# A change to a kernel

A Trainium2 kernel in raw Bass. Each change is traced through the code before it is run; then its result is given, and at the end why.

## The inputs

The reference program's inputs, by name, type and shape:

~~~text
L0_attn_x: float32 [16, 512, 128]
L0_attn_context: float32 [2, 256, 128]
L0_attn_Wqkvu: float32 [512, 128]
L0_attn_bqkvu: float32 [512]
L0_attn_Wout: float32 [128, 128]
L0_attn_bout: float32 [128]
L0_attn_theta: float32 [16, 1, 8]
L0_attn_ln_w: float32 [128]
L0_attn_ln_b: float32 [128]
L0_ffn_gate_weight: float32 [16, 128]
L0_ffn_We_gate: float32 [16, 128, 64]
L0_ffn_We_up: float32 [16, 128, 64]
L0_ffn_We_down: float32 [16, 64, 128]
L0_ffn_Ws_gate: float32 [128, 128]
L0_ffn_Ws_up: float32 [128, 128]
L0_ffn_Ws_down: float32 [128, 128]
L1_attn_ln_scale: float32 [128]
L1_attn_ln_bias: float32 [128]
L1_attn_wq: float32 [128, 128]
L1_attn_wk: float32 [128, 128]
L1_attn_wv: float32 [128, 128]
L1_ffn_w1: float32 [128, 512]
L1_ffn_b1: float32 [512]
L1_ffn_w2: float32 [512, 128]
L1_ffn_b2: float32 [128]
~~~

## The kernel

This version passes the check below. Parts that the changes do not touch are left out, as marked.

~~~python
from contextlib import ExitStack
import numpy as np
import concourse.bass as bass
from concourse import mybir
F32 = mybir.dt.float32
F32R = mybir.dt.float32r
ALU = mybir.AluOpType
ACT = mybir.ActivationFunctionType
AX = mybir.AxisListType
P = 128
NB = 16
N = 512
T = N // P
D = 128
H, DH = 16, 8
E = 16
I_E = 64
TE = E * I_E // P
NT = TE + 1
FT = 4
GRP = 4
HG = H // GRP
EPS = 1e-5
EPS_IN = 1e-6
SM_SCALE = float(D) ** -0.5
BIG_ROUND = 12582912.0
TWO_PI = (6.28125, 0.0019350051879882812, 3.020991e-07)
PI_32 = 3.1415925
class Signal:
    def __init__(self, sem, per, pre=0):
        self.sem, self.per, self.pre = sem, per, pre
    def at(self, i, n):
        return i * self.per + (self.pre + n)
class Chain:
    def __init__(self, eng, sem, per):
        self.eng, self.sem, self.per = eng, sem, per
        self.base, self.n = 0, 0
    def enter(self, turn):
        self.outside = self.base + self.n
        self.base, self.n = turn * self.per + self.outside, 0
    def leave(self, turns):
        assert self.n == self.per, f"chain: {self.n} steps in a turn, {self.per} declared"
        self.base, self.n = self.outside + turns * self.per, 0
    def step(self, ins):
        ins.then_inc(self.sem, 1)
        self.n += 1
    def settle(self):
        self.eng.wait_ge(self.sem, self.base + self.n)
MAX_ROW = 3 * DH
MOE, ATT, MLP = "moe", "att", "mlp"
SLOTS = [(MOE, 0), (MOE, 1), (ATT, 0), (ATT, 1), (MOE, 0), (MOE, 1), (MLP, 0), (MLP, 1)]
NS = len(SLOTS)
TILES = {MOE: NT, ATT: 0, MLP: FT}
def before(q, weight):
    return sum(weight[SLOTS[s % NS][0]] for s in range(q))
G_W = {MOE: NT, ATT: 0, MLP: FT}
U_W = {MOE: NT, ATT: 0, MLP: 0}
C_W = {MOE: TE, ATT: 0, MLP: 0}
D_W = {MOE: NT, ATT: 1, MLP: FT}
M_W = {MOE: 1, ATT: 0, MLP: 0}
A_W = {MOE: 0, ATT: 1, MLP: 0}
N_MOE, N_ATT = before(NS, M_W), before(NS, A_W)
DVE_STEPS = NS + 21 * N_MOE + 4 * N_ATT
POOL_STEPS = NS + 3 * N_ATT
def build_front(nc, weights, x_dram, mid_dram, ident_dram, turns):
    w = weights
    with ExitStack() as ctx:
        def sb(name, shape, dt=F32):
            return ctx.enter_context(nc.sbuf_tensor(name, shape, dt))
        def ps(name, shape):
            return ctx.enter_context(nc.psum_tensor(name, shape, F32))
        def sig(name, per, pre=0):
            return Signal(ctx.enter_context(nc.semaphore(name)), per, pre)
# ... lines 74 to 116 left out
        G = [ps(f"G{k}", [P, T, P]) for k in range(2)]
        U = [ps(f"U{k}", [P, T, P]) for k in range(2)]
        C = ps("C", [P, T, P])
        Y = ps("Y", [P, T, P])
        Z = ps("Z", [P, T, P])
        L = ps("L", [P, T, P])
        KVU = [G[1], U[0], U[1], C]
# ... lines 124 to 163 left out
        dve_own = ctx.enter_context(nc.semaphore("dve_own"))
        pool_own = ctx.enter_context(nc.semaphore("pool_own"))
# ... lines 166 to 173 left out
            def store(i):
                for p in range(2):
                    sp.wait_ge(res_done.sem, res_done.at(i, NS - 2 + p + 1))
                    sp.dma_start(md[i * 2 + p], xw[p][:]).then_inc(stored[p].sem, 16)
# ... lines 178 to 192 left out
            def rsqrt(out, tmp, mean_var, i, ready, n, done):
                pool.wait_ge(ready.sem, ready.at(i, n + 1))
                own.step(nc.gpsimd.tensor_tensor(tmp[:], mean_var[:, :, 1], w["eps"][:], ALU.add))
                own.settle()
                nc.gpsimd.tensor_tensor(out[:], tmp[:], w["minus_half"][:], ALU.pow).then_inc(done.sem, 1)
            def prep(q, i):
                rsqrt(rstd, vpe, mv, i, mv_ready, q, rstd_ready)
# ... lines 200 to 224 left out
            def split_high(q, i):
                act.wait_ge(zT_ready.sem, zT_ready.at(i, q + 1))
                nc.scalar.activation(xh[q % 2][:], Z[:], ACT.Copy).then_inc(xh_ready.sem, 1)
            def logits_half(q, i):
                if SLOTS[q % NS][0] == MOE:
                    u = before(q, M_W)
                    act.wait_ge(logits_ready.sem, logits_ready.at(i, u + 1))
                    nc.scalar.activation(lb[:], L[:, :, E:2 * E], ACT.Copy).then_inc(lb_ready.sem, 1)
            def scores(q, i):
                if SLOTS[q % NS][0] == MOE:
                    u = before(q, M_W)
                    act.wait_ge(lg_ready.sem, lg_ready.at(i, u + 1))
                    nc.scalar.activation(en[:], lg[:], ACT.Exp, scale=-1.0).then_inc(score_ready.sem, 1)
# ... lines 238 to 284 left out
            def step(ins):
                own.step(ins)
            def source(q):
                return xin[q % NS] if q % NS < 2 else xw[q % 2]
            def wait_source(q, i):
                if q % NS < 2:
                    p = q % NS
                    dve.wait_ge(x_loaded[p].sem, x_loaded[p].at(i, 16 * (1 + q // NS)))
                else:
                    dve.wait_ge(res_done.sem, res_done.at(i, q - 1))
            def mean_var(src, st, m):
                for t in range(T):
                    ins = nc.vector.bn_stats(st[:, t], src[:, t])
                step(ins)
            def aggregate(st, m, done):
                own.settle()
                nc.vector.memset(nudge[:], 0.0)
                for t in range(T):
                    ins = nc.vector.bn_aggr(m[:, t], st[:, t])
                ins.then_inc(done.sem, 1)
            def prep_stats(q, i):
                wait_source(q, i)
                mean_var(source(q), stats, mv)
            def prep_aggregate(q, i):
                aggregate(stats, mv, mv_ready)
            def prep_normalise(q, i):
                dve.wait_ge(rstd_ready.sem, rstd_ready.at(i, q + 1))
                for t in range(T):
                    ins = nc.vector.tensor_scalar(z[:, t], source(q)[:, t], mv[:, t, 0:1], rstd[:, t:t + 1],
                                                  ALU.subtract, ALU.mult)
                ins.then_inc(z_ready.sem, 1)
            def prep_split_low(q, i):
                dve.wait_ge(xh_ready.sem, xh_ready.at(i, q + 1))
                nc.vector.tensor_tensor(xl[q % 2][:], Z[:], xh[q % 2][:], ALU.subtract).then_inc(xl_ready.sem, 1)
            def prep_logits(q, i):
                if SLOTS[q % NS][0] == MOE:
                    u = before(q, M_W)
                    dve.wait_ge(lb_ready.sem, lb_ready.at(i, u + 1))
                    nc.vector.tensor_tensor(lg[:], L[:, :, 0:E], lb[:], ALU.add).then_inc(lg_ready.sem, 1)
            def wide(t):
                return t[:].broadcast_to([P, T, E])
            def pick(values, best, mask, pos):
                step(nc.vector.tensor_reduce(best[:], values[:], AX.X, ALU.max))
                own.settle()
                step(nc.vector.tensor_tensor(hit[:], values[:], wide(best), ALU.is_equal))
                own.settle()
                step(nc.vector.tensor_tensor(hit[:], hit[:], w["ramp"][:], ALU.mult))
                own.settle()
                step(nc.vector.tensor_reduce(pos[:], hit[:], AX.X, ALU.max))
                own.settle()
                step(nc.vector.tensor_tensor(mask[:], hit[:], wide(pos), ALU.is_equal))
            def prep_top1(q, i):
                if SLOTS[q % NS][0] == MOE:
                    u = before(q, M_W)
                    dve.wait_ge(score_ready.sem, score_ready.at(i, u + 1))
                    step(nc.vector.tensor_scalar(en[:], en[:], 1.0, None, ALU.add))
                    own.settle()
                    step(nc.vector.reciprocal(sc[:], en[:]))
                    own.settle()
                    pick(sc, m1, first, r1)
            def prep_top2(q, i):
                if SLOTS[q % NS][0] == MOE:
                    own.settle()
                    step(nc.vector.scalar_tensor_tensor(out=rest[:], in0=first[:], scalar=-2.0, in1=sc[:],
                                                        op0=ALU.mult, op1=ALU.add))
                    own.settle()
                    pick(rest, m1, second, r1)
# ... lines 352 to 469 left out
        def _(pe):
            def flat(t):
                return t[:].rearrange("p a b -> p (a b)")
            def transposes(q, i):
                pe.wait_ge(z_ready.sem, z_ready.at(i, q + 1))
                for t in range(T):
                    mm = pe.transpose(Z[:, t], z[:, t], w["ident"][:])
                mm.then_inc(zT_ready.sem, 1)
            def logits(q, i):
                if SLOTS[q % NS][0] == MOE:
                    pe.wait_ge(xl_ready.sem, xl_ready.at(i, q + 1))
                    for t in range(T):
                        pe.matmul(L[:, t, 0:2 * E], xh[q % 2][:, t], w["router"][:], start=True, stop=False,
                                  skip_group_check=True)
                        mm = pe.matmul(L[:, t, 0:2 * E], xl[q % 2][:, t], w["router"][:], start=False, stop=True,
                                       skip_group_check=True)
                    mm.then_inc(logits_ready.sem, 1)
            def product(bank, wh, wl, q):
                a, b = flat(xh[q % 2]), flat(xl[q % 2])
                pe.matmul(flat(bank), wh, a, start=True, stop=False)
                pe.matmul(flat(bank), wl, a, start=False, stop=False)
                return pe.matmul(flat(bank), wh, b, start=False, stop=True)
            def down(hid, wd, first, i, q):
                if first:
                    pe.wait_ge(res_done.sem, res_done.at(i, q))
                for t in range(T):
                    mm = pe.matmul(Y[:, t], hid[:, t], wd, start=(first and t == 0), stop=True,
                                   skip_group_check=True)
                mm.then_inc(down_done.sem, 1)
            transposes(0, 0)
            logits(0, 0)
            with pe.Fori(0, turns) as i:
                for q, (kind, p) in enumerate(SLOTS):
                    g0, u0, c0 = (before(q, x) for x in (G_W, U_W, C_W))
                    pe.wait_ge(xl_ready.sem, xl_ready.at(i, q + 1))
                    if kind == MOE:
                        u = before(q, M_W)
                        def dowN_MOE(n):
                            if n == 0:
                                pe.wait_ge(up_used.sem, up_used.at(i, u0 + 1))
                            else:
                                pe.wait_ge(h_ready.sem, h_ready.at(i, c0 + n))
                            down(h[n % 3], w["wd"][:, n], n == 0, i, q)
                        for n in range(NT):
# ... lines 514 to 524 left out
                            if n >= 1:
# ... lines 526 to 528 left out
                                pe.matmul(flat(C), w["pairs"][:, n - 1], flat(cT[u % 2]), start=True,
                                          stop=True).then_inc(weight_ready.sem, 1)
                            if n == 4:
                                transposes(q + 1, i)
# ... lines 533 to 535 left out
                    elif kind == ATT:
                        a = before(q, A_W)
                        product(G[0], w["wqh"][:], w["wql"][:], q).then_inc(q_mm.sem, 1)
                        for t in range(T):
                            o = flat(KVU[t])[:, 0:3 * D]
                            pe.matmul(o, xh[q % 2][:, t], w["wkvuh"][:], start=True, stop=False)
                            pe.matmul(o, xh[q % 2][:, t], w["wkvul"][:], start=False, stop=False)
                            pe.matmul(o, xl[q % 2][:, t], w["wkvuh"][:], start=False, stop=True).then_inc(kvu_mm.sem, 1)
                        pe.wait_ge(qa_ready.sem, qa_ready.at(i, a + 1))
                        pe.wait_ge(kc_ready.sem, kc_ready.at(i, a + 1))
                        for c in range(2):
                            for t in range(T):
                                mm = pe.matmul(G[0][:, c], kc[:, c, t], kvu[:, t, D:2 * D], start=(t == 0),
                                               stop=(t == T - 1), skip_group_check=True)
                        mm.then_inc(kv_mm.sem, 1)
                        transposes(q + 1, i)
                        pe.wait_ge(qc_ready.sem, qc_ready.at(i, a + 1))
                        pe.wait_ge(kvm_ready.sem, kvm_ready.at(i, a + 1))
                        for t in range(T):
                            for c in range(2):
                                mm = pe.matmul(G[1][:, t], qc[:, c, t], kvm[:, c], start=(c == 0), stop=(c == 1),
                                               skip_group_check=True)
                        mm.then_inc(o_mm.sem, 1)
                        logits(q + 1, i)
                        pe.wait_ge(og_ready.sem, og_ready.at(i, a + 1))
                        for t in range(T):
                            mm = pe.transpose(U[0][:, t], og[:, t], w["ident"][:])
                        mm.then_inc(oT_mm.sem, 1)
                        pe.wait_ge(oT_ready.sem, oT_ready.at(i, a + 1))
                        down(oT, w["wout"][:], True, i, q)
                    else:
                        for n in range(FT):
# ... lines 568 to 573 left out
                            if n == 2:
                                transposes(q + 1, i)
                        pe.wait_ge(act_done.sem, act_done.at(i, g0 + FT))
                        down(h[(FT - 1) % 3], w["w2"][:, FT - 1], False, i, q)
                        logits(q + 1, i)
SCHEDULE = [
    [("qk", 0, 6)], [("ot", -1, 3), ("qk", 0, 7)], [], [("nm", 0, 1)],
    [("ft", -1, 0)], [("ot", 0, 0), ("g", -1, 0)], [("g", -1, 1), ("g", -1, 2)], [("nm", 0, 2), ("xt", 1, 0)],
    [("g", -1, 3), ("qk", 1, 0)], [("ot", 0, 1), ("qk", 1, 1)], [("y", -1, 0)], [("nm", 0, 3), ("qk", 1, 2)],
    [("qk", 1, 3), ("v", 1, 0)], [("ot", 0, 2), ("qk", 1, 4)], [("qk", 1, 5)], [("nm", 1, 0)]]
SMALL = sum(SCHEDULE, [])
STEPS = GRP * T
AHEAD = 5
UNITS = STEPS * HG
BACK_DVE = 2 * (3 + GRP)
BACK_POOL = 2 * 4
def build_back(nc, weights, mid_dram, out_dram, batches):
    w = weights
    with ExitStack() as ctx:
        def sb(name, shape, dt=F32):
            return ctx.enter_context(nc.sbuf_tensor("b_" + name, shape, dt))
        def ps(name, shape=(P, T, P)):
            return ctx.enter_context(nc.psum_tensor("b_" + name, list(shape), F32))
        def sig(name, per):
            return Signal(ctx.enter_context(nc.semaphore("b_" + name)), per)
# ... lines 599 to 601 left out
        xx = [sb(f"xx{p}", [P, T, D]) for p in range(2)]
# ... lines 603 to 605 left out
        qt = [sb(f"qt{g}", [P, T, P], F32R) for g in range(GRP)]
        kt_ = [sb(f"kt{g}", [P, T, P], F32R) for g in range(GRP)]
        kz = [sb(f"kz{g}", [P, HG, T, P], F32R) for g in range(GRP)]
        qm = [sb(f"qm{k}", [P, T, P], F32R) for k in range(2)]
        nm = [sb(f"nm{k}", [P, T, P]) for k in range(2)]
        va = [sb(f"va{p}", [P, T, H, 32]) for p in range(2)]
        pr = [sb(f"pr{k}", [P, HG, N]) for k in range(2)]
        oTs = [sb(f"oTs{k}", [P, T, P]) for k in range(2)]
        rden = sb("rden", [P, T, HG, 1])
        osum = sb("osum", [P, T, D])
        xf = sb("xf", [P, T, D])
# ... lines 617 to 620 left out
        hid = [sb(f"hid{n}", [P, T, P]) for n in range(FT)]
        res = [sb(f"res{p}", [P, T, D]) for p in range(2)]
        nudge = sb("nudge", [P, 1])
        norm = {k: (sb(f"st{k}", [P, T, 6]), sb(f"mv{k}", [P, T, 2]), sb(f"ve{k}", [P, T]), sb(f"rs{k}", [P, T]))
                for k in ("1", "2", "f")}
        ST = [ps(f"ST{k}") for k in range(3)]
        MX = [ps(f"MX{k}") for k in range(2)]
        PV = ps("PV")
        M = [ps(f"M{k}") for k in range(2)]
        loaded = [sig(f"loaded{p}", 16) for p in range(2)]
# ... lines 631 to 635 left out
        zf_ready = sig("zf_ready", 1)
        xn_ready = sig("xn_ready", 1)
        xx_ready = sig("xx_ready", 1)
        xfb_ready = sig("xfb_ready", 1)
        xf_ready = sig("xf_ready", 1)
# ... lines 641 to 644 left out
        cleared = ctx.enter_context(nc.semaphore("b_cleared"))
        scores_mm = sig("scores_mm", UNITS)
        exp_done = sig("exp_done", UNITS)
# ... lines 648 to 650 left out
        max_done = sig("max_done", UNITS)
        per = {"qk": 2 * GRP, "ot": GRP, "nm": GRP, "ft": 1, "g": FT, "y": 1, "xt": 1, "v": 1}
        made = {k: sig(f"made_{k}", n) for k, n in per.items()}
        used = {k: sig(f"used_{k}", n) for k, n in per.items()}
        dve_own = ctx.enter_context(nc.semaphore("b_dve_own"))
        pool_own = ctx.enter_context(nc.semaphore("b_pool_own"))
        md = mid_dram.rearrange("b (p t) d -> b p t d", p=P)
        od = out_dram.rearrange("b (p t) d -> b p t d", p=P)
        class Batch:
            def __init__(self, turn, off):
                self.turn, self.off = turn, off
                self.parity = off % 2
                known = isinstance(turn, int)
                self.exists = not known or 0 <= 2 * turn + off < batches
            def __add__(self, k):
                return Batch(self.turn, self.off + k)
            @property
            def number(self):
                return self.turn * 2 + self.off
            def at(self, signal, n):
                return self.turn * (2 * signal.per) + (self.off * signal.per + n)
            def at_own(self, signal, n):
                return self.turn * signal.per + ((self.off - self.parity) // 2 * signal.per + n)
        def bank_of(name, n):
            return M[[(a, c) for a, _, c in SMALL].index((name, n)) % 2]
        def program(eng, batch_steps, chain=None):
            for off in (-1, 0, 1):
                batch_steps(Batch(0, off))
            last = batches // 2 - 1
            if last > 1:
                with eng.Fori(1, last) as i:
                    if chain:
                        chain.enter(i - 1)
                    batch_steps(Batch(i, 0))
                    batch_steps(Batch(i, 1))
                    if chain:
                        chain.leave(last - 1)
            for off in (0, 1, 2):
                batch_steps(Batch(last, off))
        block = ctx.enter_context(nc.Block())
        @block.sync
        def _(sp):
            def spread_keys(B, g):
                if not B.exists:
                    return
                sp.wait_ge(used["qk"].sem, B.at(used["qk"], 2 * g + 1))
                if isinstance(B.turn, int) and B.number == 0:
                    sp.wait_ge(cleared, g + 1)
                else:
                    sp.wait_ge(scores_mm.sem, (B + -1).at(scores_mm, (g + 1) * T * HG))
                for j in range(HG):
                    rows = slice(32 * j, 32 * j + 32)
                    sp.dma_start(kz[g][rows, j].bitcast(F32), kt_[g][rows].bitcast(F32)).then_inc(spread[g].sem, 16)
            def batch_steps(B):
                nxt, prv = B + 1, B + -1
                if nxt.exists:
                    p = nxt.parity
                    if not isinstance(nxt.turn, int) or nxt.number >= 2:
                        sp.wait_ge(xx_ready.sem, B.at(xx_ready, 0))
                    sp.dma_start(x[p][:], md[nxt.number]).then_inc(loaded[p].sem, 16)
                spread_keys(B, GRP - 1)
                spread_keys(nxt, 0)
                if prv.exists:
                    p = prv.parity
                    sp.wait_ge(used["y"].sem, prv.at(used["y"], 1))
                    sp.dma_start(od[prv.number], res[p][:]).then_inc(stored[p].sem, 16)
                for g in range(1, GRP - 1):
                    spread_keys(nxt, g)
            program(sp, batch_steps)
            for p in range(2):
                sp.wait_ge(stored[p].sem, 16 * (batches // 2))
        @block.gpsimd
        def _(pool):
            own = Chain(pool, pool_own, BACK_POOL)
            def rsqrt(k, B, eps):
                _, mv, ve, rs = norm[k]
                pool.wait_ge(mv_ready[k].sem, B.at(mv_ready[k], 1))
                own.step(nc.gpsimd.tensor_tensor(ve[:], mv[:, :, 1], w[eps][:], ALU.add))
                own.settle()
                nc.gpsimd.tensor_tensor(rs[:], ve[:], w["minus_half"][:], ALU.pow).then_inc(rs_ready[k].sem, 1)
            def batch_steps(B):
                nxt, prv = B + 1, B + -1
                if nxt.exists:
                    rsqrt("1", nxt, "eps")
                    rsqrt("2", nxt, "eps_in")
                if prv.exists:
                    rsqrt("f", prv, "eps")
                if nxt.exists:
                    pool.wait_ge(z2_ready.sem, nxt.at(z2_ready, 1))
                    own.step(nc.gpsimd.tensor_tensor(xn[:], z[:], w["lns"][:], ALU.mult))
                    own.settle()
                    nc.gpsimd.tensor_tensor(xn[:], xn[:], w["lnsb"][:], ALU.add).then_inc(xn_ready.sem, 1)
                    pool.wait_ge(xn_ready.sem, nxt.at(xn_ready, 1))
                    nc.gpsimd.tensor_tensor(xx[nxt.parity][:], x[nxt.parity][:], xn[:],
                                            ALU.add).then_inc(xx_ready.sem, 1)
                if prv.exists:
                    nc.gpsimd.tensor_tensor(xfb[:], xf[:], w["b2h"][:], ALU.add).then_inc(xfb_ready.sem, 1)
            for g in range(GRP):
                nc.gpsimd.memset(kz[g][:].bitcast(F32), 0.0).then_inc(cleared, 1)
            for p in range(2):
                own.step(nc.gpsimd.memset(va[p][:], 0.0))
# ... lines 752 to 756 left out
        def _(act):
            def small(B, name, n):
                if not B.exists:
                    return
                p = B.parity
                act.wait_ge(made[name].sem, B.at(made[name], n + 1))
                m = bank_of(name, n)
                if name == "qk":
                    if not isinstance(B.turn, int) or B.number * 2 * GRP + n >= 2:
                        act.wait_ge(used["qk"].sem, B.at(used["qk"], n - 1))
                    if n % 2 == 1:
                        ins = nc.scalar.activation(part[0][:], m[:], ACT.Copy, scale=w["keep"][:, 0:1])
                    else:
                        ins = nc.scalar.activation(part[1][:], m[:], ACT.Identity, scale=w["keep"][:, 2:3],
                                                   bias=w["keep"][:, 4:5])
                    ins.then_inc(part_ready.sem, 1)
                elif name == "xt":
                    nc.scalar.activation(xh[p][:], m[:], ACT.Copy).then_inc(xh_ready.sem, 1)
                elif name == "ft":
                    nc.scalar.activation(fh[:], m[:], ACT.Copy).then_inc(fh_ready.sem, 1)
                elif name == "v":
                    nc.scalar.activation(va[p][:, :, :, 0:DH], m[:].rearrange("p t (h e) -> p t h e", h=H),
                                         ACT.Copy).then_inc(used["v"].sem, 1)
                elif name == "g":
                    nc.scalar.activation(hid[n][:], m[:], ACT.Relu, bias=w["b1"][:, n:n + 1]).then_inc(used["g"].sem, 1)
            def weights_out(B, g):
                if B.exists:
                    act.wait_ge(pv_mm.sem, B.at(pv_mm, T * (g + 1)))
                    nc.scalar.activation(oTs[g % 2][:], PV[:], ACT.Copy).then_inc(pv_out.sem, 1)
            def batch_steps(B):
                nxt, prv = B + 1, B + -1
                for k in range(STEPS):
                    for j in range(HG):
                        if B.exists:
                            u = k * HG + j
                            act.wait_ge(scores_mm.sem, B.at(scores_mm, u + 1))
                            if j == 0 and (k >= 2 or not isinstance(B.turn, int) or B.number > 0):
                                act.wait_ge(pv_mm.sem, B.at(pv_mm, k - 1))
                            nc.scalar.activation(pr[k % 2][:, j], ST[u % 3][:].rearrange("p a b -> p (a b)"),
                                                 ACT.Exp, scale=SM_SCALE).then_inc(exp_done.sem, 1)
                        if j == 1 and k % T == 0:
                            if k == 0:
                                weights_out(prv, GRP - 1)
                            else:
                                weights_out(B, k // T - 1)
                        if j == 1:
                            for name, rel, n in SCHEDULE[k]:
                                if name not in ("ot", "nm", "y"):
                                    small(B + rel, name, n)
            program(act, batch_steps)
        @block.vector
        def _(dve):
            own = Chain(dve, dve_own, BACK_DVE)
            def stats(k, src):
                st, mv, _, _ = norm[k]
                for t in range(T):
                    ins = nc.vector.bn_stats(st[:, t], src[:, t])
                own.step(ins)
                own.settle()
                nc.vector.memset(nudge[:], 0.0)
                for t in range(T):
                    ins = nc.vector.bn_aggr(mv[:, t], st[:, t])
                ins.then_inc(mv_ready[k].sem, 1)
            def normalise(k, out, src, B, done):
                _, mv, _, rs = norm[k]
                dve.wait_ge(rs_ready[k].sem, B.at(rs_ready[k], 1))
                for t in range(T):
                    ins = nc.vector.tensor_scalar(out[:, t], src[:, t], mv[:, t, 0:1], rs[:, t:t + 1],
                                                  ALU.subtract, ALU.mult)
                ins.then_inc(done.sem, 1)
            def small(B, name, n):
                if not B.exists:
                    return
                p = B.parity
                m = bank_of(name, n)
                if name == "qk":
                    dve.wait_ge(part_ready.sem, B.at(part_ready, n + 1))
                    out, c = (kt_ if n % 2 == 0 else qt)[n // 2], 3 if n % 2 == 0 else 1
                    if n % 2 == 0 and (not isinstance(B.turn, int) or B.number > 0):
                        dve.wait_ge(spread[n // 2].sem, B.at(spread[n // 2], 0))
                    nc.vector.scalar_tensor_tensor(out=out[:], in0=m[:], scalar=w["keep"][:, c:c + 1],
                                                   in1=part[1 - n % 2][:], op0=ALU.mult,
                                                   op1=ALU.add).then_inc(used["qk"].sem, 1)
                elif name == "xt":
                    dve.wait_ge(xh_ready.sem, B.at(xh_ready, 1))
                    nc.vector.tensor_tensor(xl[p][:], m[:], xh[p][:], ALU.subtract).then_inc(used["xt"].sem, 1)
                elif name == "ft":
                    dve.wait_ge(fh_ready.sem, B.at(fh_ready, 1))
                    nc.vector.tensor_tensor(fl[:], m[:], fh[:], ALU.subtract).then_inc(used["ft"].sem, 1)
                elif name == "nm":
                    dve.wait_ge(made["nm"].sem, B.at(made["nm"], n + 1))
                    nc.vector.tensor_tensor(qm[n % 2][:], qt[n][:], m[:], ALU.subtract).then_inc(used["nm"].sem, 1)
                elif name == "ot":
                    dve.wait_ge(made["ot"].sem, B.at(made["ot"], n + 1))
                    if n > 0 or not isinstance(B.turn, int) or B.number > 0:
                        dve.wait_ge(used["ot"].sem, B.at(used["ot"], n))
                    o = m[:].rearrange("p t (j r) -> p t j r", j=HG)
                    own.step(nc.vector.reciprocal(rden[:], o[:, :, :, DH:DH + 1]))
                    own.settle()
                    for t in range(T):
                        ins = nc.vector.tensor_tensor(
                            osum[:, t, n * HG * DH:(n + 1) * HG * DH].rearrange("p (j e) -> p j e", j=HG),
                            o[:, t, :, 0:DH], rden[:, t].broadcast_to([P, HG, DH]), ALU.mult)
                    ins.then_inc(used["ot"].sem, 1)
                elif name == "y":
                    dve.wait_ge(made["y"].sem, B.at(made["y"], 1))
                    dve.wait_ge(xfb_ready.sem, B.at(xfb_ready, 1))
                    if not isinstance(B.turn, int) or B.number >= 2:
                        dve.wait_ge(stored[p].sem, B.at_own(stored[p], 0))
                    nc.vector.scalar_tensor_tensor(out=res[p][:], in0=m[:], scalar=0.5, in1=xfb[:], op0=ALU.mult,
                                                   op1=ALU.add).then_inc(used["y"].sem, 1)
            def side(B, k):
                nxt, prv = B + 1, B + -1
                if k == 0 and nxt.exists:
                    p = nxt.parity
                    dve.wait_ge(loaded[p].sem, nxt.at_own(loaded[p], 16))
                    stats("1", x[p])
                if k == 1 and nxt.exists:
                    normalise("1", z, x[nxt.parity], nxt, z1_ready)
                if k == 2 and nxt.exists:
                    dve.wait_ge(z1_ready.sem, nxt.at(z1_ready, 1))
                    stats("2", z)
                if k == 2 and prv.exists:
                    dve.wait_ge(used["ot"].sem, prv.at(used["ot"], GRP))
                    dve.wait_ge(xx_ready.sem, prv.at(xx_ready, 1))
                    if not isinstance(prv.turn, int) or prv.number >= 1:
                        dve.wait_ge(xfb_ready.sem, prv.at(xfb_ready, 0))
                    nc.vector.tensor_tensor(xf[:], osum[:], xx[prv.parity][:], ALU.add).then_inc(xf_ready.sem, 1)
                    dve.wait_ge(xf_ready.sem, prv.at(xf_ready, 1))
                    stats("f", xf)
                if k == 3 and nxt.exists:
                    normalise("2", z, z, nxt, z2_ready)
                if k == 3 and prv.exists:
                    normalise("f", zf, xf, prv, zf_ready)
            def maximum(B, u):
                g, j, t = u // (HG * T), u // T % HG, u % T
                dve.wait_ge(first_mm.sem, B.at(first_mm, u + 1))
                c = 32 * j + MAX_ROW
                nc.vector.tensor_reduce(nm[g % 2][:, t, c:c + 1], MX[u % 2][:].rearrange("p a b -> p (a b)"), AX.X,
                                        ALU.max).then_inc(max_done.sem, 1)
            def batch_steps(B):
                for k in range(STEPS):
                    C, s = (B, k + AHEAD) if k + AHEAD < STEPS else (B + 1, k + AHEAD - STEPS)
                    if C.exists:
                        for t in range(T):
                            maximum(C, s * T + t)
                    for name, rel, n in SCHEDULE[k]:
                        if name not in ("v", "g"):
                            small(B + rel, name, n)
                    side(B, k)
# ... lines 907 to 911 left out
        def _(pe):
            def flat(t):
                return t[:].rearrange("p a b -> p (a b)")
            def product(bank, wh, wl, a, b):
                pe.matmul(flat(bank), wh, flat(a), start=True, stop=False)
                pe.matmul(flat(bank), wl, flat(a), start=False, stop=False)
                return pe.matmul(flat(bank), wh, flat(b), start=False, stop=True)
            def small(B, name, n):
                if not B.exists:
                    return
                p = B.parity
                pos = [(a, c) for a, _, c in SMALL].index((name, n))
                m = M[pos % 2]
                here = B + -SMALL[pos][1]
                for back in range(2, len(SMALL), 2):
                    before_name, before_rel, before_n = SMALL[pos - back]
                    other = here + (before_rel - (1 if pos < back else 0))
                    if other.exists:
                        pe.wait_ge(used[before_name].sem, other.at(used[before_name], before_n + 1))
                        break
                if name == "qk":
                    g = n // 2
                    pe.wait_ge(used["xt"].sem, B.at(used["xt"], 1))
                    r = "kr" if n % 2 == 0 else "qr"
                    mm = product(m, w[r + "h"][:, g], w[r + "l"][:, g], xh[p], xl[p])
                elif name == "xt":
                    pe.wait_ge(xn_ready.sem, B.at(xn_ready, 1))
                    for t in range(T):
                        mm = pe.transpose(m[:, t], xn[:, t], w["ident"][:])
                elif name == "ft":
                    pe.wait_ge(zf_ready.sem, B.at(zf_ready, 1))
                    for t in range(T):
                        mm = pe.transpose(m[:, t], zf[:, t], w["ident"][:])
                elif name == "v":
                    pe.wait_ge(used["xt"].sem, B.at(used["xt"], 1))
                    for t in range(T):
                        pe.matmul(m[:, t], xh[p][:, t], w["wvh"][:], start=True, stop=False, skip_group_check=True)
                        pe.matmul(m[:, t], xh[p][:, t], w["wvl"][:], start=False, stop=False, skip_group_check=True)
                        mm = pe.matmul(m[:, t], xl[p][:, t], w["wvh"][:], start=False, stop=True,
                                       skip_group_check=True)
                elif name == "nm":
                    pe.wait_ge(max_done.sem, B.at(max_done, (n + 1) * HG * T))
                    for t in range(T):
                        mm = pe.transpose(m[:, t], nm[n % 2][:, t], w["ident"][:])
                elif name == "ot":
                    pe.wait_ge(pv_out.sem, B.at(pv_out, n + 1))
                    for t in range(T):
                        mm = pe.transpose(m[:, t], oTs[n % 2][:, t], w["ident"][:])
                elif name == "g":
                    pe.wait_ge(used["ft"].sem, B.at(used["ft"], 1))
                    mm = product(m, w["w1h"][:, n], w["w1l"][:, n], fh, fl)
                else:
                    pe.wait_ge(used["g"].sem, B.at(used["g"], FT))
                    for t in range(T):
                        for f in range(FT):
                            mm = pe.matmul(m[:, t], hid[f][:, t], w["w2"][:, f], start=(f == 0), stop=(f == FT - 1),
                                           skip_group_check=True)
                mm.then_inc(made[name].sem, 1)
            def scores(B, k, j):
                g, u = k // T, k * HG + j
                if k % T == 0 and j == 0:
                    pe.wait_ge(used["nm"].sem, B.at(used["nm"], g + 1))
                if u >= 3:
                    pe.wait_ge(exp_done.sem, B.at(exp_done, u - 2))
                elif not isinstance(B.turn, int) or B.number > 0:
                    last = max(v for v in range(UNITS) if v % 3 == u % 3)
                    pe.wait_ge(exp_done.sem, B.at(exp_done, last + 1 - UNITS))
                pe.matmul(flat(ST[u % 3]), kz[g][:, j, k % T], flat(qm[g % 2]), start=True,
                          stop=True).then_inc(scores_mm.sem, 1)
            def first_scores(B, s, t):
                u = s * T + t
                g, j = u // (HG * T), u // T % HG
                if t == 0 and j == 0:
                    pe.wait_ge(spread[g].sem, B.at(spread[g], 16 * HG))
                    pe.wait_ge(used["qk"].sem, B.at(used["qk"], 2 * g + 2))
                if u >= 2 or not isinstance(B.turn, int) or B.number > 0:
                    pe.wait_ge(max_done.sem, B.at(max_done, u - 1))
                pe.matmul(flat(MX[u % 2]), qt[g][:, t], kz[g][:, j].rearrange("p a b -> p (a b)"), start=True,
                          stop=True).then_inc(first_mm.sem, 1)
            def weighted(B, k):
                if not B.exists:
                    return
                g, kt = k // T, k % T
                pe.wait_ge(exp_done.sem, B.at(exp_done, HG * (k + 1)))
                if kt == 0:
                    if g == 0:
                        pe.wait_ge(used["v"].sem, B.at(used["v"], 1))
                    if g > 0 or not isinstance(B.turn, int) or B.number > 0:
                        pe.wait_ge(pv_out.sem, B.at(pv_out, g))
                for j in range(HG):
                    mm = pe.matmul(flat(PV)[32 * j:32 * j + 32], va[B.parity][:, kt, g * HG + j], pr[k % 2][:, j],
                                   start=(kt == 0), stop=(kt == T - 1), skip_group_check=True)
                mm.then_inc(pv_mm.sem, 1)
            def batch_steps(B):
                for k in range(STEPS):
                    C, s = (B, k + AHEAD) if k + AHEAD < STEPS else (B + 1, k + AHEAD - STEPS)
                    for j in range(HG):
                        if B.exists:
                            scores(B, k, j)
                        if C.exists:
                            first_scores(C, s, j)
                        if j == 0:
                            if k == 0:
                                weighted(B + -1, STEPS - 1)
                            else:
                                weighted(B, k - 1)
                        if j == 1:
                            for name, rel, n in SCHEDULE[k]:
                                small(B + rel, name, n)
            program(pe, batch_steps)
def split(nc, own, raw, high, low):
    own.step(nc.vector.tensor_copy(high, raw))
    own.settle()
    own.step(nc.vector.tensor_tensor(low, raw, high, ALU.subtract))
BACK_WEIGHTS = ("ident", "b1", "b2h", "w2", "lns", "lnsb", "keep", "w1h", "w1l", "qrh", "qrl", "krh", "krl", "wvh",
                "wvl", "minus_half", "eps", "eps_in")
def build_weights(nc, front, back, a):
    w, wanted = {}, {}
    def sb(name, shape, dt=F32):
        wanted[name] = (shape, dt)
# ... lines 1032 to 1048 left out
    for name, (shape, _) in plain.items():
# ... lines 1050 to 1066 left out
    for scope, keep in ((back, True), (front, False)):
        for name, (shape, dt) in wanted.items():
            if (name in BACK_WEIGHTS) == keep:
                w[name] = scope.enter_context(nc.sbuf_tensor("w_" + name, shape, dt))
    with ExitStack() as tmp:
        def scratch(name, shape, dt=F32):
            return tmp.enter_context(nc.sbuf_tensor("t_" + name, shape, dt))
# ... lines 1074 to 1082 left out
        loaded = tmp.enter_context(nc.semaphore("w_loaded"))
        angle_ready = tmp.enter_context(nc.semaphore("w_angle"))
        table_ready = tmp.enter_context(nc.semaphore("w_table"))
        dve_own = tmp.enter_context(nc.semaphore("w_dve"))
# ... lines 1087 to 1108 left out
        def _(sp):
            for k, (dst, src) in enumerate(loads):
                sp.dma_start(dst, src).then_inc(loaded, 16)
# ... lines 1112 to 1146 left out
        def _(act):
            n = 0
            for m in "tc":
                for f in ("sin", "cos"):
                    n += 1
                    act.wait_ge(angle_ready, n)
                    nc.scalar.activation(w[f"{f}_{m}"][:], angle[m, f][:], ACT.Sin).then_inc(table_ready, 1)
# ... lines 1154 to 1156 left out
    def rows(v, n=T):
        v = np.asarray(v).reshape(-1)
        return np.ascontiguousarray(np.broadcast_to(v, (P, n) + v.shape))
# ... lines 1160 to 1165 left out
    pos = (T * tok[:, None] + np.arange(T)[None, :]).astype(f)
# ... lines 1167 to 1200 left out
def kernel(**inputs):
# ... lines 1202 to 1205 left out
    for name, a in lay_out(inputs).items():
        a = np.ascontiguousarray(a)
        arrays[f"in_{name}"] = a
        args[name] = nc.dram_tensor(f"in_{name}", a.shape, mybir.dt.from_np(a.dtype), kind="ExternalInput").ap()
    shape = arrays["in_x"].shape
    assert shape == (NB, N, D)
    mid = nc.dram_tensor("mid", shape, F32, kind="Internal").ap()
    out = nc.dram_tensor("out", shape, F32, kind="ExternalOutput").ap()
# ... lines 1214 to 1221 left out
~~~

## The check

Each version is built for the chip and then run in the instruction-level simulator with its race detector on. The run must end, and the outputs must be finite and agree with the reference within bounds. A version can fail by a data race, a semaphore race, a deadlock, NaN or inf, wrong values, a read of memory that it has not written, or a refusal by the build. The simulator fills memory that was never written with NaN and refuses most reads of bytes that still belong to an earlier tile. The race detector takes semaphore waits and drains, with what follows from them, as order. Queue order serves between TensorE's matmuls and transposes, except in the row-tile case below; on another engine it does not order a compute instruction's write after an earlier compute instruction's read, whatever the distance. It also counts as data races, when nothing orders them, two engines on one PSUM bank and 32-partition quadrant, reads included; two matmuls from different row tiles of one tiling mode into one bank and quadrant; and two Pool instructions in which different Q7 cores both read or both write the same 16 partitions, the cores being counted from each operand's start partition. A wait on an engine's compute instruction covers its earlier compute instructions. Most reads of SBUF or PSUM bytes last written under another tensor's name are refused, padding included.

## Change 1, to the kernel above

~~~diff
--- before.py
+++ after.py
@@ -577,14 +577,16 @@
                         down(h[(FT - 1) % 3], w["w2"][:, FT - 1], False, i, q)
                         logits(q + 1, i)
 SCHEDULE = [
-    [("qk", 0, 6)], [("ot", -1, 3), ("qk", 0, 7)], [], [("nm", 0, 1)],
-    [("ft", -1, 0)], [("ot", 0, 0), ("g", -1, 0)], [("g", -1, 1), ("g", -1, 2)], [("nm", 0, 2), ("xt", 1, 0)],
-    [("g", -1, 3), ("qk", 1, 0)], [("ot", 0, 1), ("qk", 1, 1)], [("y", -1, 0)], [("nm", 0, 3), ("qk", 1, 2)],
-    [("qk", 1, 3), ("v", 1, 0)], [("ot", 0, 2), ("qk", 1, 4)], [("qk", 1, 5)], [("nm", 1, 0)]]
+    [("qk", 0, 4), ("qk", 0, 5)], [("ot", -1, 3)], [("qk", 0, 6)], [("nm", 0, 1)],
+    [("qk", 0, 7)], [("ot", 0, 0)], [("ft", -1, 0)], [("nm", 0, 2), ("g", -1, 0)],
+    [("xt", 1, 0), ("g", -1, 1)], [("ot", 0, 1), ("qk", 1, 0)], [("qk", 1, 1), ("v", 1, 0)],
+    [("nm", 0, 3), ("g", -1, 2)], [("qk", 1, 2), ("qk", 1, 3)], [("ot", 0, 2), ("g", -1, 3)], [("y", -1, 0)],
+    [("nm", 1, 0)]]
 SMALL = sum(SCHEDULE, [])
 STEPS = GRP * T
 AHEAD = 5
 UNITS = STEPS * HG
+ST_BANKS, MX_BANKS = 2, 3
 BACK_DVE = 2 * (3 + GRP)
 BACK_POOL = 2 * 4
 def build_back(nc, weights, mid_dram, out_dram, batches):
@@ -623,8 +625,8 @@
         nudge = sb("nudge", [P, 1])
         norm = {k: (sb(f"st{k}", [P, T, 6]), sb(f"mv{k}", [P, T, 2]), sb(f"ve{k}", [P, T]), sb(f"rs{k}", [P, T]))
                 for k in ("1", "2", "f")}
-        ST = [ps(f"ST{k}") for k in range(3)]
-        MX = [ps(f"MX{k}") for k in range(2)]
+        ST = [ps(f"ST{k}") for k in range(ST_BANKS)]
+        MX = [ps(f"MX{k}") for k in range(MX_BANKS)]
         PV = ps("PV")
         M = [ps(f"M{k}") for k in range(2)]
         loaded = [sig(f"loaded{p}", 16) for p in range(2)]
@@ -708,14 +710,14 @@
                     if not isinstance(nxt.turn, int) or nxt.number >= 2:
                         sp.wait_ge(xx_ready.sem, B.at(xx_ready, 0))
                     sp.dma_start(x[p][:], md[nxt.number]).then_inc(loaded[p].sem, 16)
-                spread_keys(B, GRP - 1)
-                spread_keys(nxt, 0)
+                for g in range(2, GRP):
+                    spread_keys(B, g)
+                for g in range(2):
+                    spread_keys(nxt, g)
                 if prv.exists:
                     p = prv.parity
                     sp.wait_ge(used["y"].sem, prv.at(used["y"], 1))
                     sp.dma_start(od[prv.number], res[p][:]).then_inc(stored[p].sem, 16)
-                for g in range(1, GRP - 1):
-                    spread_keys(nxt, g)
             program(sp, batch_steps)
             for p in range(2):
                 sp.wait_ge(stored[p].sem, 16 * (batches // 2))
@@ -732,6 +734,13 @@
                 nxt, prv = B + 1, B + -1
                 if nxt.exists:
                     rsqrt("1", nxt, "eps")
+                if prv.exists:
+                    pool.wait_ge(used["ot"].sem, prv.at(used["ot"], GRP))
+                    if not isinstance(prv.turn, int) or prv.number >= 1:
+                        pool.wait_ge(xfb_ready.sem, prv.at(xfb_ready, 0))
+                        pool.wait_ge(zf_ready.sem, prv.at(zf_ready, 0))
+                    nc.gpsimd.tensor_tensor(xf[:], osum[:], xx[prv.parity][:], ALU.add).then_inc(xf_ready.sem, 1)
+                if nxt.exists:
                     rsqrt("2", nxt, "eps_in")
                 if prv.exists:
                     rsqrt("f", prv, "eps")
@@ -744,6 +753,7 @@
                     nc.gpsimd.tensor_tensor(xx[nxt.parity][:], x[nxt.parity][:], xn[:],
                                             ALU.add).then_inc(xx_ready.sem, 1)
                 if prv.exists:
+                    pool.wait_ge(xf_ready.sem, prv.at(xf_ready, 1))
                     nc.gpsimd.tensor_tensor(xfb[:], xf[:], w["b2h"][:], ALU.add).then_inc(xfb_ready.sem, 1)
             for g in range(GRP):
                 nc.gpsimd.memset(kz[g][:].bitcast(F32), 0.0).then_inc(cleared, 1)
@@ -792,7 +802,7 @@
                             act.wait_ge(scores_mm.sem, B.at(scores_mm, u + 1))
                             if j == 0 and (k >= 2 or not isinstance(B.turn, int) or B.number > 0):
                                 act.wait_ge(pv_mm.sem, B.at(pv_mm, k - 1))
-                            nc.scalar.activation(pr[k % 2][:, j], ST[u % 3][:].rearrange("p a b -> p (a b)"),
+                            nc.scalar.activation(pr[k % 2][:, j], ST[u % ST_BANKS][:].rearrange("p a b -> p (a b)"),
                                                  ACT.Exp, scale=SM_SCALE).then_inc(exp_done.sem, 1)
                         if j == 1 and k % T == 0:
                             if k == 0:
@@ -851,6 +861,8 @@
                     if n > 0 or not isinstance(B.turn, int) or B.number > 0:
                         dve.wait_ge(used["ot"].sem, B.at(used["ot"], n))
                     o = m[:].rearrange("p t (j r) -> p t j r", j=HG)
+                    if n == 0 and (not isinstance(B.turn, int) or B.number > 0):
+                        dve.wait_ge(xf_ready.sem, B.at(xf_ready, 0))
                     own.step(nc.vector.reciprocal(rden[:], o[:, :, :, DH:DH + 1]))
                     own.settle()
                     for t in range(T):
@@ -876,23 +888,18 @@
                 if k == 2 and nxt.exists:
                     dve.wait_ge(z1_ready.sem, nxt.at(z1_ready, 1))
                     stats("2", z)
-                if k == 2 and prv.exists:
-                    dve.wait_ge(used["ot"].sem, prv.at(used["ot"], GRP))
-                    dve.wait_ge(xx_ready.sem, prv.at(xx_ready, 1))
-                    if not isinstance(prv.turn, int) or prv.number >= 1:
-                        dve.wait_ge(xfb_ready.sem, prv.at(xfb_ready, 0))
-                    nc.vector.tensor_tensor(xf[:], osum[:], xx[prv.parity][:], ALU.add).then_inc(xf_ready.sem, 1)
+                if k == 3 and prv.exists:
                     dve.wait_ge(xf_ready.sem, prv.at(xf_ready, 1))
                     stats("f", xf)
-                if k == 3 and nxt.exists:
+                if k == 4 and nxt.exists:
                     normalise("2", z, z, nxt, z2_ready)
-                if k == 3 and prv.exists:
+                if k == 5 and prv.exists:
                     normalise("f", zf, xf, prv, zf_ready)
             def maximum(B, u):
                 g, j, t = u // (HG * T), u // T % HG, u % T
                 dve.wait_ge(first_mm.sem, B.at(first_mm, u + 1))
                 c = 32 * j + MAX_ROW
-                nc.vector.tensor_reduce(nm[g % 2][:, t, c:c + 1], MX[u % 2][:].rearrange("p a b -> p (a b)"), AX.X,
+                nc.vector.tensor_reduce(nm[g % 2][:, t, c:c + 1], MX[u % MX_BANKS][:].rearrange("p a b -> p (a b)"), AX.X,
                                         ALU.max).then_inc(max_done.sem, 1)
             def batch_steps(B):
                 for k in range(STEPS):
@@ -916,12 +923,7 @@
                 pe.matmul(flat(bank), wh, flat(a), start=True, stop=False)
                 pe.matmul(flat(bank), wl, flat(a), start=False, stop=False)
                 return pe.matmul(flat(bank), wh, flat(b), start=False, stop=True)
-            def small(B, name, n):
-                if not B.exists:
-                    return
-                p = B.parity
-                pos = [(a, c) for a, _, c in SMALL].index((name, n))
-                m = M[pos % 2]
+            def wait_small_bank(B, pos):
                 here = B + -SMALL[pos][1]
                 for back in range(2, len(SMALL), 2):
                     before_name, before_rel, before_n = SMALL[pos - back]
@@ -929,6 +931,25 @@
                     if other.exists:
                         pe.wait_ge(used[before_name].sem, other.at(used[before_name], before_n + 1))
                         break
+            def mlp_out(B, t):
+                if not B.exists:
+                    return
+                m = bank_of("y", 0)
+                if t == 0:
+                    wait_small_bank(B, SMALL.index(("y", -1, 0)))
+                    pe.wait_ge(used["g"].sem, B.at(used["g"], FT))
+                for f in range(FT):
+                    mm = pe.matmul(m[:, t], hid[f][:, t], w["w2"][:, f], start=(f == 0), stop=(f == FT - 1),
+                                   skip_group_check=True)
+                if t == T - 1:
+                    mm.then_inc(made["y"].sem, 1)
+            def small(B, name, n):
+                if not B.exists:
+                    return
+                p = B.parity
+                pos = [(a, c) for a, _, c in SMALL].index((name, n))
+                m = M[pos % 2]
+                wait_small_bank(B, pos)
                 if name == "qk":
                     g = n // 2
                     pe.wait_ge(used["xt"].sem, B.at(used["xt"], 1))
@@ -957,26 +978,22 @@
                     pe.wait_ge(pv_out.sem, B.at(pv_out, n + 1))
                     for t in range(T):
                         mm = pe.transpose(m[:, t], oTs[n % 2][:, t], w["ident"][:])
-                elif name == "g":
+                else:
                     pe.wait_ge(used["ft"].sem, B.at(used["ft"], 1))
                     mm = product(m, w["w1h"][:, n], w["w1l"][:, n], fh, fl)
-                else:
-                    pe.wait_ge(used["g"].sem, B.at(used["g"], FT))
-                    for t in range(T):
-                        for f in range(FT):
-                            mm = pe.matmul(m[:, t], hid[f][:, t], w["w2"][:, f], start=(f == 0), stop=(f == FT - 1),
-                                           skip_group_check=True)
                 mm.then_inc(made[name].sem, 1)
+            def wait_bank(B, u, done, banks):
+                if u >= banks:
+                    pe.wait_ge(done.sem, B.at(done, u - banks + 1))
+                elif not isinstance(B.turn, int) or B.number > 0:
+                    last = max(v for v in range(UNITS) if v % banks == u % banks)
+                    pe.wait_ge(done.sem, B.at(done, last + 1 - UNITS))
             def scores(B, k, j):
                 g, u = k // T, k * HG + j
                 if k % T == 0 and j == 0:
                     pe.wait_ge(used["nm"].sem, B.at(used["nm"], g + 1))
-                if u >= 3:
-                    pe.wait_ge(exp_done.sem, B.at(exp_done, u - 2))
-                elif not isinstance(B.turn, int) or B.number > 0:
-                    last = max(v for v in range(UNITS) if v % 3 == u % 3)
-                    pe.wait_ge(exp_done.sem, B.at(exp_done, last + 1 - UNITS))
-                pe.matmul(flat(ST[u % 3]), kz[g][:, j, k % T], flat(qm[g % 2]), start=True,
+                wait_bank(B, u, exp_done, ST_BANKS)
+                pe.matmul(flat(ST[u % ST_BANKS]), kz[g][:, j, k % T], flat(qm[g % 2]), start=True,
                           stop=True).then_inc(scores_mm.sem, 1)
             def first_scores(B, s, t):
                 u = s * T + t
@@ -984,9 +1001,8 @@
                 if t == 0 and j == 0:
                     pe.wait_ge(spread[g].sem, B.at(spread[g], 16 * HG))
                     pe.wait_ge(used["qk"].sem, B.at(used["qk"], 2 * g + 2))
-                if u >= 2 or not isinstance(B.turn, int) or B.number > 0:
-                    pe.wait_ge(max_done.sem, B.at(max_done, u - 1))
-                pe.matmul(flat(MX[u % 2]), qt[g][:, t], kz[g][:, j].rearrange("p a b -> p (a b)"), start=True,
+                wait_bank(B, u, max_done, MX_BANKS)
+                pe.matmul(flat(MX[u % MX_BANKS]), qt[g][:, t], kz[g][:, j].rearrange("p a b -> p (a b)"), start=True,
                           stop=True).then_inc(first_mm.sem, 1)
             def weighted(B, k):
                 if not B.exists:
@@ -1015,7 +1031,9 @@
                                 weighted(B + -1, STEPS - 1)
                             else:
                                 weighted(B, k - 1)
-                        if j == 1:
+                        if ("y", -1, 0) in SCHEDULE[k]:
+                            mlp_out(B + -1, j)
+                        elif j == 1:
                             for name, rel, n in SCHEDULE[k]:
                                 small(B + rel, name, n)
             program(pe, batch_steps)
~~~

### Trace

1. Hunks in order.
 - SCHEDULE is reordered and ST_BANKS=2, MX_BANKS=3 are added. This touches the M banks, because a bank is the position parity in SMALL.
 - ST becomes 2 PSUM tensors and MX becomes 3.
 - SP `batch_steps`: spread (B,2), (B,3), (nxt,0), (nxt,1), then the store.
 - Pool: the `xf` add moves here, with waits on used["ot"], xfb_ready and zf_ready. A wait on xf_ready precedes `xfb`.
 - ACT: exp indexes ST by ST_BANKS.
 - DVE `ot`: n==0 waits on xf_ready.
 - DVE `side`: the xf add goes, stats f moves to k=3, normalise 2 to k=4, normalise f to k=5; `maximum` indexes MX by MX_BANKS.
 - PE: `wait_small_bank` is factored out, `mlp_out` is spread over j, `wait_bank` is generic.

2. SMALL by position: 0 qk4, 1 qk5, 2 ot3, 3 qk6, 4 nm1, 5 qk7, 6 ot0, 7 ft, 8 nm2, 9 g0, 10 xt, 11 g1, 12 ot1, 13 qk0, 14 qk1, 15 v, 16 nm3, 17 g2, 18 qk2, 19 qk3, 20 ot2, 21 g3, 22 y, 23 nm0. That is 24 entries, so parity is stable across batches and each (name, n) occurs once. Bank 0 has the even ones.

3. Does each M bank user wait for the previous one? `SMALL[pos - back]` wraps to negative indices with one batch less.
 - First: in step B=-1 qk1 (pos 14) skips ot1 and finds xt (pos 10) of batch 0; qk2 skips nm3 and finds qk1.
 - Middle: qk4 finds pos 22, y of B-2; qk5 finds nm0 of B itself (rel 1-1=0).
 - Last step, B=16: ot3 skips qk4 and finds y of 14; ft skips to g3 of 14; y skips to ot3 of 15.
 Each is the real last user, and `used` comes from the last reader: for qk and xt the DVE reads after part_ready or xh_ready. No bank conflict arises.

4. Do keys and queries come in time? First scores of group g run AHEAD=5: g0 at k=11 of the step before, g1 at k=15, g2 at k=3, g3 at k=7. Their qk pairs are at k=9/10, k=12, k=0 and k=2/4. All precede. SP's order follows qk4 (k=0), qk6 (k=2), qk0 (k=9), qk2 (k=12), y (k=14). A spread also waits for `scores_mm` of the earlier batch at 16(g+1), finished at k=4g+3 of the earlier step. Batch 0 uses `cleared`, and `spread_keys(B, 2)` with B=Batch(0,0) takes that branch. DVE overwrites kt_ only after `spread[n // 2]` of the batch before. The next load is issued at the top of the following SP step, after y at k=14, and DVE waits for it only in `side` at k=0 of that step. The SP order makes no cycle.

5. xh/xl of a batch are now read until k=4 of its own step. The next writer of that parity is the xt at k=8 of the following step, gated by made["xt"], behind those products on PE. The Trainium skill's TensorE page states that matmuls complete in program order.

6. Bank rotation. `wait_bank` at u=2 with ST waits for exp_done 1, the reader of unit 0. At the boundary, UNITS=64: ST u=0 takes last=62, value -1; u=1 takes 63, value 0. MX has 64%3=1: u=0 takes last=63 (bank 0), value 0; u=1 takes 61, -2; u=2 takes 62, -1. All name the real last reader. Totals: ST 2 + MX 3 + PV 1 + M 2 = 8 banks, the whole of PSUM.

7. Can two ST banks close a cycle? scores(k,3), u=4k+3, waits exp_done 4k+2, that is exp(k,1), which ACT issues before its small work. scores(k+1,0) waits exp(k,2), behind ACT smalls, which need PE smalls at (k,1), already issued. Those PE smalls wait only for users of an earlier k. exp at (k,0) waits pv_mm k-1, issued by PE in step k-1. No cycle.

8. xf on Pool: legal engine, all operands in SBUF. osum: the wait for used["ot"] at GRP covers all four pieces. The old xx_ready wait is gone; is xx written under an order? xx of prv was written on Pool two steps earlier. For the race detector, Pool does not order itself by queue. But later `own.settle()` calls wait on later Pool instructions: for prv=0, the rsqrt of B=0. For prv=15, xx15 is issued in B=14, xfb 13 follows it, and B=15 waits for xfb_ready 14. Covered in every case.

9. Does Pool overwrite xx too early? nxt and prv share parity, so xx[nxt.parity] overwrites what xf just read. Between them stand rsqrt 2's `own.step` and `own.settle`, issued after xf. That wait covers xf's read.

10. xf overwritten: readers are xfb of the batch before (xfb_ready wait), and DVE stats f and normalise f (zf_ready wait, normalise being last). For prv=1 both values are 1. osum overwritten: ot0 waits xf_ready at B.number, i.e. xf of B-1; later pieces follow. xfb overwritten: the reader y of B-2 at k=14 of step B-1 precedes stats f on DVE, whose mv_ready Pool waits for in rsqrt f before xfb.

11. DVE/Pool cycle? DVE: stats 1 k0, ot3 and normalise 1 k1, stats 2 k2, stats f k3, normalise 2 k4, normalise f k5. Pool: rsqrt 1, xf (needs ot3, k1), rsqrt 2 (k2), rsqrt f (k3), xn (z2, k4), xx, xfb. Each Pool wait names a DVE step not behind a later Pool result. ft at k=6 then has zf; xt at k=8 has xn. zf overwritten at k=5: the earlier ft was awaited by DVE through fh_ready. Chain totals per batch stay 3+GRP and 4.

12. `mlp_out`: HG=T=4, so j=0..3 covers t=0..3. It runs at k=14 even where B is absent, since the j loop is unconditional. At j=0 it waits for ot2 (k=13) and all four g (last k=13), both from earlier steps. Interleaved matmuls use other banks, and each t's group closes before the next start, so clearing bits loses nothing. hid is rewritten only after made["g"] behind y on PE. fh is rewritten after made["ft"], behind g3.

13. nm keeps k=3, 7, 11, 15; group maxima end at k=2, 6, 10, 14, so nm and qm reuse keeps the same distances. qt[3] is rewritten at k=4, after nm3 of the batch before at k=11, with PE waits between.

14. No fault found. The riskiest new access is Pool's write of xx[nxt.parity] after xf read the same buffer, closed by `own.settle()` in rsqrt 2. The forecast is a pass.

Verdict before the run: it passes the check (chance of passing: 91 in 100).

### Result

The version passed the check.

## Why change 1 passed

A near version deadlocked:

~~~text
DeadlockException: Deadlock detected!
simulate(): machine quiescent with 11 timeline(s) still parked — deadlock:
  Core 0: PE waits for DVE, DVE waits for PE.
  The program has branches, so an instruction said to be still to come may never run.
  Core 0: PE is stuck at I-7707 (EventSemaphore, just before kernel.py:922): b_used_ot (Sem188) is 5 and must be >= 6. DVE I-5513 (TensorTensor, kernel.py:868) would add 1, but comes 7 instructions after I-5503, where DVE is stuck; 18 more instructions would add to it.
[cut]
~~~

From that version to this one:

~~~diff
--- before.py
+++ after.py
@@ -578,9 +578,9 @@
                         logits(q + 1, i)
 SCHEDULE = [
-    [("qk", 0, 6)], [("ot", -1, 3), ("qk", 0, 7)], [], [("nm", 0, 1)],
-    [], [("ot", 0, 0)], [("ft", -1, 0)], [("nm", 0, 2), ("xt", 1, 0)],
-    [("qk", 1, 0), ("v", 1, 0)], [("ot", 0, 1), ("qk", 1, 1), ("g", -1, 0)], [("g", -1, 1), ("g", -1, 2)],
-    [("nm", 0, 3), ("qk", 1, 2)], [("qk", 1, 3), ("g", -1, 3)], [("ot", 0, 2), ("qk", 1, 4)], [("y", -1, 0)],
-    [("qk", 1, 5), ("nm", 1, 0)]]
+    [("qk", 0, 4), ("qk", 0, 5)], [("ot", -1, 3)], [("qk", 0, 6)], [("nm", 0, 1)],
+    [("qk", 0, 7)], [("ot", 0, 0)], [("ft", -1, 0)], [("nm", 0, 2), ("g", -1, 0)],
+    [("xt", 1, 0), ("g", -1, 1)], [("ot", 0, 1), ("qk", 1, 0)], [("qk", 1, 1), ("v", 1, 0)],
+    [("nm", 0, 3), ("g", -1, 2)], [("qk", 1, 2), ("qk", 1, 3)], [("ot", 0, 2), ("g", -1, 3)], [("y", -1, 0)],
+    [("nm", 1, 0)]]
 SMALL = sum(SCHEDULE, [])
 STEPS = GRP * T
@@ -711,6 +711,7 @@
                         sp.wait_ge(xx_ready.sem, B.at(xx_ready, 0))
                     sp.dma_start(x[p][:], md[nxt.number]).then_inc(loaded[p].sem, 16)
-                spread_keys(B, GRP - 1)
-                for g in range(GRP - 1):
+                for g in range(2, GRP):
+                    spread_keys(B, g)
+                for g in range(2):
                     spread_keys(nxt, g)
                 if prv.exists:
~~~

The place most easily broken is the shared M banks under the new SCHEDULE. `wait_small_bank` makes an entry wait for the entry two positions back, and PE runs its smalls at j == 1. DVE runs `small` only after all four `maximum` calls of the same k, and the last two need `first_scores` at j = 2 and 3, which PE issues afterwards. So an entry must not share a k with the entry two positions back if DVE releases it. This rule comes from the code.

The near version broke it in `[("ot", 0, 1), ("qk", 1, 1), ("g", -1, 0)]` at k=9: positions 10, 11, 12, so g0 of batch 0 waits for ot1 of batch 1, `used["ot"]` at 4 + 2 = 6. The message prints exactly that: 5, "must be >= 6", with DVE 7 instructions short. DVE likely stands at unit 58's `first_mm` wait (s = 14), which PE would feed after g0; the message does not name that wait. At B = 0 there is no g0, which fits the stall appearing with batch 1.

In this version the line `[("xt", 1, 0), ("g", -1, 1)], [("ot", 0, 1), ("qk", 1, 0)], [("qk", 1, 1), ("v", 1, 0)],` and its neighbours hold at most two entries per k, so two positions back is always an earlier k.

On a chip. No chip run of this version is shown, and a pass in the simulator leaves that open.

The trace in hindsight. The forecast was right. Step 7 decided it with "Those PE smalls wait only for users of an earlier k", which is the rule the near version broke. It is true here, but it was asserted without counting entries per k, and only the ACT side was followed; the DVE maxima behind `first_scores` were not. Step 3 proved which user each wait names, not that DVE could reach it. Step 14 put the riskiest spot at `xx`, which holds, while the near run failed in the schedule. Recounted: 24 entries, the wraps of step 3, the bank values of step 6, 8 PSUM banks, and steps 8 to 10 all agree with the code. The pass also settles, in the simulator, the Pool ordering of `xf` and `xx`.

To carry over. When a static schedule of shared PSUM banks is reordered, check that the entry whose release each entry awaits sits in an earlier step, if the releasing engine first needs matmuls that PE issues later in the same step.
